# A change to a kernel

A Trainium2 kernel in raw Bass. Each change is traced through the code before it is run; then its result is given, and at the end why.

## The inputs

From the reference program:

~~~python
kernel_name = 'mk_decoder_preln_d2_seqx_r4_7cd703'
~~~

The reference program's inputs, by name, type and shape:

~~~text
x: float32 [16, 100, 256]
ctx_1024: float32 [16, 361, 256]
mask_BxSxS2_bk1: bool [16, 100, 361]
L0_attn_w_in: float32 [128, 256]
L0_attn_w_out: float32 [256, 128]
L0_attn_w_gate: float32 [256, 256]
L0_attn_b_gate: float32 [256]
L0_attn_log_decay: float32 [64]
L0_attn_frequency: float32 [64]
L0_attn_coupling: float32 [4, 16, 16]
L0_attn_w_mlp1: float32 [1024, 256]
L0_attn_b_mlp1: float32 [1024]
L0_attn_w_mlp2: float32 [256, 1024]
L0_attn_b_mlp2: float32 [256]
L0_attn_ln1_g: float32 [256]
L0_attn_ln1_b: float32 [256]
L0_attn_ln2_g: float32 [256]
L0_attn_ln2_b: float32 [256]
L0_xattn_Wq: float32 [256, 256]
L0_xattn_bq: float32 [256]
L0_xattn_Wk: float32 [256, 256]
L0_xattn_bk: float32 [256]
L0_xattn_Wv: float32 [256, 256]
L0_xattn_bv: float32 [256]
L0_xattn_Wo: float32 [256, 256]
L0_xattn_bo: float32 [256]
L0_ffn_group_centroids: float32 [8, 256]
L0_ffn_expert_centroids: float32 [32, 256]
L0_ffn_bias: float32 [32]
L0_ffn_wg: float32 [32, 256, 512]
L0_ffn_wu: float32 [32, 256, 512]
L0_ffn_wd: float32 [32, 512, 256]
L0_ffn_sg: float32 [256, 512]
L0_ffn_su: float32 [256, 512]
L0_ffn_sd: float32 [512, 256]
L1_attn_Wq: float32 [256, 256]
L1_attn_bq: float32 [256]
L1_attn_Wk: float32 [256, 256]
L1_attn_bk: float32 [256]
L1_attn_Wv: float32 [256, 256]
L1_attn_bv: float32 [256]
L1_attn_Wo: float32 [256, 256]
L1_attn_bo: float32 [256]
L1_xattn_Wq: float32 [256, 256]
L1_xattn_bq: float32 [256]
L1_xattn_Wk: float32 [256, 256]
L1_xattn_bk: float32 [256]
L1_xattn_Wv: float32 [256, 256]
L1_xattn_bv: float32 [256]
L1_xattn_Wo: float32 [256, 256]
L1_xattn_bo: float32 [256]
L1_ffn_gate_w: float32 [8, 256]
L1_ffn_gate_b: float32 [8]
L1_ffn_expert_bias: float32 [8]
L1_ffn_w1: float32 [8, 256, 1024]
L1_ffn_b1: float32 [8, 1024]
L1_ffn_w2: float32 [8, 1024, 256]
L1_ffn_b2: float32 [8, 256]
~~~

## The kernel

This version passes the check below. Parts that the changes do not touch are left out, as marked.

~~~python
from contextlib import contextmanager
import numpy as np
import concourse.bass as bass
from concourse import mybir
from concourse.alu_op_type import AluOpType as ALU
F32 = mybir.dt.float32
BF16 = mybir.dt.bfloat16
I32 = mybir.dt.int32
U32 = mybir.dt.uint32
U8 = mybir.dt.uint8
ACT = mybir.ActivationFunctionType
AX = mybir.AxisListType
P = 128
B, T, D = 16, 100, 256
G = 4
NG = B // G
GT = G * T
S2 = 361
H, DH = 16, 16
# ... lines 20 to 23 left out
NSTATE = 64
# ... lines 25 to 58 left out
START = {}
# ... lines 60 to 64 left out
SEGMENTS = [(0, START["x0_wk"][0]), (START["x0_wk"][0], START["x0_wq"][0]), (START["x0_wq"][0], TOTAL)]
BWIDTHS = [("ident_b", P), ("big_diag", G * T), ("head_sel", H), ("before", T), ("ones_b", T)]
BSTART = {}
# ... lines 68 to 74 left out
SHIFT_ROW = 6 * DH
# ... lines 76 to 93 left out
def host_layout(inp):
# ... lines 95 to 98 left out
    def row(v):
        return np.broadcast_to(v[None, :], (P, v.shape[0]))
# ... lines 101 to 105 left out
    by_dim = np.arange(D).reshape(2, H // 2, DH).transpose(0, 2, 1).reshape(-1)
    w_in_t = inp["L0_attn_w_in"].T
    bd = np.zeros((P, P), np.float32)
    for part in range(2):
        for h in range(4):
            at = part * NSTATE + 16 * h
            bd[at:at + 16, at:at + 16] = inp["L0_attn_coupling"][h]
# ... lines 113 to 165 left out
    head_sel = np.zeros((P, H), np.float32)
    for part in range(2):
        head_sel[SHIFT_ROW + part * H + np.arange(H), np.arange(H)] = 1.0
    before = np.zeros((P, T), np.float32)
    before[:T] = (t[:, None] < t[None, :])
    c = {"ident_b": np.eye(P), "big_diag": big.reshape(P, -1), "head_sel": head_sel,
# ... lines 172 to 174 left out
    return {
        "x": inp["x"],
        "ctx_t": ctx.reshape(B, S2, KD, P).transpose(0, 3, 2, 1),
        "mask": inp["mask_BxSxS2_bk1"],
# ... lines 179 to 188 left out
class Program:
    def __init__(self, nc, ins, out):
        self.nc = nc
        self.ins = ins
# ... lines 193 to 196 left out
        self.q_stack = [dram(f"q_stack_{l}", [2, 6, P, B, T], BF16) for l in range(3)]
        self.k_stack = [dram("k_stack_0", [B, 6, P, 2, S2], BF16), dram("k_stack_1", [2, 6, P, B, T], BF16),
# ... lines 199 to 219 left out
    def load_segment(self, engine, k):
        at, end = SEGMENTS[k]
        engine.dma_start(self.packed[:, at:end], self.ins["packed"][:, at:end]).then_inc(self.segment_in[k], 16)
    def w(self, name, k=None):
        at, width = START[name]
        ap = self.packed[:, at:at + width]
        return ap if k is None else ap.rearrange("p (k n) -> p k n", k=k)
    def c(self, name):
        at, width = BSTART[name]
        return self.consts[:, at:at + width]
# ... lines 230 to 235 left out
    def sbuf(name, shape, dt=F32):
        cm = nc.sbuf_tensor(f"{label}_{name}", shape, dt)
        cms.append(cm)
        return cm.__enter__()
# ... lines 240 to 248 left out
def stage_setup(prog):
    nc = prog.nc
    with stage(nc, "setup") as (sem, sbuf, psum):
# ... lines 252 to 265 left out
        with nc.Block() as block:
# ... lines 267 to 273 left out
            def _(v):
# ... lines 275 to 294 left out
                for table, by_pos in ((prog.rot_cos, halfa), (prog.rot_sin, sn)):
                    view = table[:].rearrange("p (g t) -> p g t", g=G)
                    for at in (0, CHUNK):
                        width = min(CHUNK, T - at)
                        step(nc.vector.tensor_copy(
                            view[:, :, at:at + width],
                            by_pos[:, 0:width].unsqueeze(1).broadcast_to([P, G, width])))
# ... lines 302 to 342 left out
def stage_mixer(prog):
# ... lines 344 to 346 left out
    LAYERS = ((0, "x0"), (2, "x1"))
    UNITS = G * len(LAYERS)
    STORED = len(K_PARTS) * 16
    with stage(nc, "mixer") as (sem, sbuf, psum):
# ... lines 351 to 400 left out
        def earlier(engine, semaphore, n, per=1):
            if not (isinstance(n, int) and n == 1):
                engine.wait_ge(semaphore, n * per - per)
        def wait_unit(engine, semaphore, n, u, back=0):
# ... lines 405 to 414 left out
        with nc.Block() as block:
            @block.sync
            def _(sp):
# ... lines 418 to 422 left out
                def step(n, n_next):
                    for u in range(UNITS):
                        layer, l = LAYERS[u % 2][0], u % 2
                        wait_unit(sp, v_part3, n, u)
                        dst = prog.k_stack[layer][bass.ds(n * G + (u // 2 - G), 1)]
                        for k, at, end, by in K_PARTS:
                            places = dst[:, at:end:by].rearrange("b g p m n -> p (b g) (m n)")
                            sp.dma_start(places, part[u % 4][:, k].rearrange("p m n -> p (m n)").unsqueeze(1)
                                         .broadcast_to(places.shape)
# ... lines 432 to 442 left out
            def _(ve):
# ... lines 444 to 463 left out
                def normalise(k, dst, src, n):
                    ve.wait_ge(g_rstd[k], n)
                    for j in range(G):
                        ins = nc.vector.tensor_scalar(dst[:, j, :], src[:, j, :], mv[:, k, j, 0:1],
# ... lines 468 to 481 left out
                def step(n, n_next):
# ... lines 483 to 503 left out
                    for h in range(2):
                        ins = nc.vector.tensor_tensor(
                            z[:, 2 * h:2 * h + 2, :], bank[4 + h][0:T, :].rearrange("p (g d) -> p g d", g=2),
                            prog.w("b_gate_row")[0:T].unsqueeze(1).broadcast_to([T, 2, D]), ALU.add)
# ... lines 508 to 551 left out
            def _(g):
# ... lines 553 to 570 left out
                def step(n, n_next):
# ... lines 572 to 578 left out
                    nc.gpsimd.tensor_tensor(base[:], base[:],
                                            prog.w("b_mlp2_row")[0:T].unsqueeze(1).broadcast_to([T, G, D]),
# ... lines 581 to 707 left out
def stage_queries(prog, layer, combine):
    nc = prog.nc
    with_keys = combine
    name = ("x0", "s", "x1")[layer]
    x_dram = prog.x_shared if combine else prog.x[(1, 3, 4)[layer]]
    KINDS = [("q", prog.q_stack[layer], Q_PARTS)]
    if with_keys:
        KINDS.append(("k", prog.k_stack[layer], K_PARTS))
    NK = len(KINDS)
    STORED = KD * len(Q_PARTS) * 16
    with stage(nc, f"queries{layer}") as (sem, sbuf, psum):
# ... lines 719 to 751 left out
        def earlier(engine, semaphore, n, per=1):
# ... lines 753 to 762 left out
        with nc.Block() as block:
            @block.sync
            def _(sp):
# ... lines 766 to 769 left out
                def step(n, n_next):
# ... lines 771 to 778 left out
                    for c, (_, stack, parts) in enumerate(KINDS):
                        sp.wait_ge(v_part3[c], n)
                        for m in range(KD):
                            for k, at, end, by in parts:
                                places = stack[m, at:end:by, :, bass.ds((n - 1) * G, G)].rearrange("g p b t -> p g (b t)")
                                sp.dma_start(places, part[c][:, k, m].unsqueeze(1).broadcast_to(places.shape)
# ... lines 785 to 791 left out
                for c in range(NK):
# ... lines 793 to 798 left out
            def _(ve):
# ... lines 800 to 846 left out
                def biased(n, c):
# ... lines 848 to 850 left out
                    for m in range(KD):
# ... lines 852 to 855 left out
                        for rot, (dst, table) in enumerate(((full[c], "rope_cos"), (turned[c], "rope_sin"))):
                            bias = prog.w(f"{name}_b{kind}" + ("_rot" if rot else ""))[:, m:m + 1]
                            ins = nc.vector.scalar_tensor_tensor(
                                dst[:, m, :].rearrange("p (g t) -> p g t", g=G),
                                banks_of(c, rot, m).rearrange("p (g t) -> p g t", g=G), bias,
                                prog.w(table).unsqueeze(1).broadcast_to([P, G, T]), ALU.add, ALU.mult)
# ... lines 862 to 878 left out
                def step(n, n_next):
# ... lines 880 to 889 left out
                    for c in range(NK):
# ... lines 891 to 912 left out
                        g.wait_ge(v_add[1][0], n - 1)
                    g.dma_start(left[:], group(x_dram, n)).then_inc(x_in, 16)
                def root(n):
                    g.wait_ge(v_stat, n)
                    nc.gpsimd.tensor_tensor(rstd[:], var[:], prog.half_neg[0:T, :], ALU.pow).then_inc(g_rstd, 1)
                if combine:
                    load(1)
                    gather(1, 0)
                    gather(1, 1)
                    for n in range(1, NG):
                        gather(n + 1, 0)
                        root(n)
                        load(n + 1)
                        gather(n + 1, 1)
                    root(NG)
                else:
                    with g.Fori(1, NG + 1) as i:
                        root(i)
            @block.scalar
            def _(act):
                def turn(n):
                    act.wait_ge(pe_xt, n)
                    if with_keys:
                        earlier(act, xt_stored, n, KD * 16)
                    nc.scalar.copy(xt[:, 0, :], bank[0][:, 0:GT]).then_inc(a_xt, 1)
                def step(n, n_next):
                    for c in range(NK):
                        act.wait_ge(full_ready[c], n)
                        earlier(act, stored[c], n, STORED)
                        nc.scalar.copy(part[c][:, 0], full[c][:]).then_inc(a_part1[c], 1)
                    for c in range(NK):
                        act.wait_ge(v_rest[c], n)
                        nc.scalar.copy(part[c][:, 1], rest[c][:]).then_inc(a_part2[c], 1)
                    if n_next is not None:
                        turn(n_next)
                run(act, turn, step)
            @block.tensor
            def _(pe):
                def turn(n):
                    pe.wait_ge(v_norm, n)
                    if with_keys:
                        earlier(pe, v_turn[1], n)
                    for c in range(KD):
                        for j in range(G):
                            ins = nc.tensor.transpose(bank[c][:, j * T:(j + 1) * T], xh[:, j, c * P:(c + 1) * P],
                                                      prog.w("ident")[0:T, 0:T])
                    ins.then_inc(pe_xt, 1)
                def step(n, n_next):
                    pe.wait_ge(a_xt, n)
                    pe.wait_ge(v_xt, n)
                    for c, (kind, _, _) in enumerate(KINDS):
                        earlier(pe, full_ready[c], n)
                        for rot in range(2 if with_keys else 1):
                            weights = prog.w(f"{name}_w{kind}" + ("_rot" if rot else ""), KD)
                            for m in range(KD):
                                for k in range(KD):
                                    ins = nc.tensor.matmul(banks_of(c, rot, m), weights[:, k, m * P:(m + 1) * P],
                                                           xt[:, k, :], start=(k == 0), stop=(k == KD - 1))
                        ins.then_inc(pe_k[c], 1)
                    if n_next is not None:
                        turn(n_next)
                run(pe, turn, step)
def stage_attention(prog, layer):
    nc = prog.nc
    name = ("x0", "s", "x1")[layer]
    masked = layer == 2
    NK = (S2, T, S2)[layer]
# ... lines 980 to 987 stand in the diff
    NPU = NQ * NKT
    HH = H // 2
    at_unit = {-(-(u + 1) * (NPU - (NKT > 1)) // NU) - 1: u for u in range(NU)}
    shift_by_vector = layer == 1
    if NKT > 1:
        LAST_AV, SHIFT_B, ROWS, TURN, OUT, SHIFT_A = 1, 2, 3, 5, 7, 9
        av_at = {3 * g + 4: g for g in range(NQ - 1)}
    else:
        LAST_AV, SHIFT_B, ROWS, TURN, OUT, SHIFT_A = 0, 0, 1, 2, 3, 3
        av_at = {g + 1: g for g in range(NQ - 1)}
    with stage(nc, f"attn{layer}") as (sem, sbuf, psum):
        def pair(label):
            return [sem(f"{label}{s}") for s in range(2)]
        half_in = [pair(f"half_in{h}_") for h in range(2)]
        src_in, x_in, mask_in = pair("src_in"), pair("x_in"), pair("mask_in")
        g_base, g_mask = pair("g_base"), pair("g_mask")
        pe_score, v_max = pair("pe_score"), pair("v_max")
        v_split = [pair(f"v_split{h}_") for h in range(2)]
        pe_shift = [pair(f"pe_shift{h}_") for h in range(2)]
        v_shift = [pair(f"v_shift{h}_") for h in range(2)]
        g_shift = [pair(f"g_shift{h}_") for h in range(2)]
        pe_val, v_val = pair("pe_val"), pair("v_val")
        pe_prob, a_prob = pair("pe_prob"), pair("a_prob")
        pe_av = pair("pe_av")
        a_acc = pair("a_acc")
        pe_rows, v_rows, pe_turn, v_turn, pe_out, v_out = (
            pair(n) for n in ("pe_rows", "v_rows", "pe_turn", "v_turn", "pe_out", "v_out"))
        v_link = [pair(f"v_link{k}_") for k in range(6)]
        stored, out_free = pair("stored"), pair("out_free")
# ... lines 1017 to 1024 stand in the diff
        xo = [sbuf(f"xo{s}", [T, D]) for s in range(2)]
        val = [sbuf(f"val{s}", [P, NKT, H, 2 * DH]) for s in range(2)]
        prob = sbuf("prob", [P, 2, NKT, GT])
        nmax = [sbuf(f"nmax{s}", [T, H]) for s in range(2)]
        split = [[sbuf(f"split{h}_{s}", [T, 2, H], BF16) for s in range(2)] for h in range(2)]
        shift = [sbuf(f"shift{h}", [P, T], BF16) for h in range(2)]
        acc = sbuf("acc", [P, GT])
        rden = sbuf("rden", [T, H])
        rows = sbuf("rows", [T, H, DH])
# ... lines 1034 to 1040 stand in the diff
        ps_misc = psum("ps_misc", [P, 512])
# ... lines 1042 to 1047 stand in the diff
            with engine.Fori(1, 7) as i:
                step(1, i, i, i + 1)
                step(0, i + 1, i, i + 1)
            step(1, 7, 7, 8)
            step(0, 8, 7, 8)
            step(1, 8, 8, None)
            tail(1, 8)
        with nc.Block() as block:
            @block.sync
# ... lines 1057 to 1068 stand in the diff
                def load_x(s, n):
                    sp.dma_start(xin[s][:], x_dram[bass.ds(seq(s, n), 1)].rearrange("b t d -> t (b d)")
                                 ).then_inc(x_in[s], 16)
                def load_mask(s, n):
                    sp.dma_start(mask8[s][:], prog.ins["mask"][bass.ds(seq(s, n), 1)].rearrange("b t n -> t (b n)")
                                 ).then_inc(mask_in[s], 16)
                def store(s, n):
                    sp.wait_ge(v_out[s], n)
                    sp.dma_start(out_dram[bass.ds(seq(s, n), 1)].rearrange("b t d -> t (b d)"), xo[s][:]
                                 ).then_inc(stored[s], 16)
                    sp.wait_ge(stored[s], n * 16)
                    sp.sem_inc(out_free[s], 1)
                def step(s, n, n_prev, n_next, more=True):
                    if more:
                        if masked:
                            sp.wait_ge(g_mask[s], n)
                            load_mask(s, n + 1)
                        sp.wait_ge(pe_val[s], n * NKT)
                        load_src(s, n + 1)
                        sp.wait_ge(g_base[s], n)
                        load_x(s, n + 1)
                        sp.wait_ge(pe_prob[s], n * NPU - NPU // 2)
                        load_half(s, n + 1, 0)
                    if n_prev is not None:
                        store(1 - s, n_prev)
                    if more:
                        sp.wait_ge(pe_prob[s], n * NPU)
                        load_half(s, n + 1, 1)
                for s in range(2):
                    sp.sem_inc(out_free[s], 1)
                    load_half(s, 1, 0)
                    if masked:
                        load_mask(s, 1)
                    load_half(s, 1, 1)
                    load_src(s, 1)
                    load_x(s, 1)
                step(0, 1, None, 1)
                with sp.Fori(1, 7) as i:
                    step(1, i, i, i + 1)
                    step(0, i + 1, i, i + 1)
                step(1, 7, 7, 8)
                step(0, 8, 7, 8, more=False)
                step(1, 8, 8, None, more=False)
                store(1, 8)
            @block.tensor
            def _(pe):
                def score_unit(s, n, u, n_cur):
                    if u == 0 or u == NU // 2:
                        pe.wait_ge(half_in[2 * u // NU][s], n * 32)
                    if u == 0 and masked:
                        pe.wait_ge(g_mask[s], n)
                    if u >= 2:
                        pe.wait_ge(v_max[s], n * NU - NU + u - 1)
                    elif n_cur is not None:
                        pe.wait_ge(v_val[1 - s], n_cur)
# ... lines 1124 to 1134 stand in the diff
                    pe.wait_ge(src_in[s], n * 16)
                    for t, (at, rows_) in enumerate(KEYS):
                        if t % 2 == 0:
                            pe.wait_ge(v_max[s], n * NU - (1 if len(KEYS) > 2 and t < 2 else 0))
                        for k in range(KD):
                            ins = nc.tensor.matmul(ps_score[0:rows_, t, 0:D], src[s][:, k, at:at + rows_],
                                                   prog.w(f"{name}_wv", KD)[:, k, :], start=(k == 0), stop=(k == KD - 1))
                        ins.then_inc(pe_val[s], 1)
                def shift_rows(s, n, h):
                    pe.wait_ge(v_split[h][s], n)
                    nc.tensor.transpose(ps_misc[:].bitcast(BF16)[SHIFT_ROW:P, 0:T],
                                        split[h][s][:].rearrange("t a h -> t (a h)"), ident_b[0:T, 0:T]
# ... lines 1147 to 1153 stand in the diff
                        pe.wait_ge((v_shift if shift_by_vector else g_shift)[2 * k // NPU][s], n)
                    if k >= 2:
                        pe.wait_ge(a_prob[s], n * NPU - NPU + k - 1)
                    elif n_prev is not None:
# ... lines 1158 to 1170 stand in the diff
                    if q4 == 0:
                        pe.wait_ge(v_val[s], n)
                        if n_prev is not None:
                            pe.wait_ge(a_acc[1 - s], n_prev)
                    for t, (_, rows_) in enumerate(KEYS):
                        pe.wait_ge(a_prob[s], n * NPU + (q4 * NKT + t + 1 - NPU))
                        for j in range(G):
                            ins = nc.tensor.matmul(ps_acc[32 * j:32 * j + 32, q4 * T:(q4 + 1) * T],
                                                   val[s][0:rows_, t, q4 * G + j, :],
                                                   prob[0:rows_, q4 % 2, t, j * T:(j + 1) * T],
                                                   start=(t == 0), stop=(t == NKT - 1))
                    ins.then_inc(pe_av[s], 1)
                def to_rows(s, n):
                    pe.wait_ge(a_acc[s], n)
                    for q4 in range(NQ):
                        ins = nc.tensor.transpose(ps_misc[0:T, q4 * P:(q4 + 1) * P], acc[:, q4 * T:(q4 + 1) * T], ident)
                    ins.then_inc(pe_rows[s], 1)
                def turn(s, n):
                    pe.wait_ge(v_rows[s], n)
                    for k in range(KD):
                        ins = nc.tensor.transpose(ps_misc[:, k * T:(k + 1) * T],
                                                  rows[:].rearrange("t h d -> t (h d)")[:, k * P:(k + 1) * P],
                                                  ident[0:T, 0:T])
                    ins.then_inc(pe_turn[s], 1)
                def project(s, n):
                    pe.wait_ge(v_turn[s], n)
                    for k in range(KD):
                        ins = nc.tensor.matmul(ps_misc[0:T, 0:D], turned[:, k, :], prog.w(f"{name}_wo", KD)[:, k, :],
                                               start=(k == 0), stop=(k == KD - 1))
                    ins.then_inc(pe_out[s], 1)
                def head(s, n, n_cur):
                    for u in range(NU):
                        score_unit(s, n, u, n_cur)
                    shift_rows(s, n, 0)
                    values(s, n)
                def step(s, n, n_prev, n_next):
                    for k in range(NPU):
                        prob_unit(s, n, k, n_prev)
                        if k == LAST_AV and n_prev is not None:
                            weigh_values(1 - s, n_prev, NQ - 1, None)
                        if k in av_at:
                            weigh_values(s, n, av_at[k], n_prev)
                        if k == SHIFT_B:
                            pe.wait_ge(v_shift[0][s], n)
                            shift_rows(s, n, 1)
                        if n_prev is not None:
                            if k == ROWS:
                                pe.wait_ge(v_shift[1][s], n)
                                to_rows(1 - s, n_prev)
                            if k == TURN:
                                turn(1 - s, n_prev)
                            if k == OUT:
                                project(1 - s, n_prev)
                        if n_next is not None:
                            if k in at_unit:
                                score_unit(1 - s, n_next, at_unit[k], n)
                            if k == SHIFT_A:
                                if n_prev is not None:
                                    pe.wait_ge(v_out[1 - s], n_prev)
                                else:
                                    pe.wait_ge(v_shift[1][s], n)
                                shift_rows(1 - s, n_next, 0)
                    if n_next is not None:
                        values(1 - s, n_next)
                def tail(s, n):
                    weigh_values(s, n, NQ - 1, None)
                    pe.wait_ge(v_out[1 - s], n)
                    to_rows(s, n)
                    turn(s, n)
                    project(s, n)
                pe.wait_ge(consts_set, 1)
                run(pe, head, step, tail)
            @block.scalar
            def _(act):
                def step(s, n, n_prev, n_next):
                    for k in range(NPU):
                        q4, t = k // NKT, k % NKT
                        rows_ = KEYS[t][1]
                        act.wait_ge(pe_prob[s], n * NPU - NPU + k + 1)
                        if t == 0:
                            if q4 >= 2:
                                act.wait_ge(pe_av[s], n * NQ - NQ + q4 - 1)
                            elif n_prev is not None:
                                act.wait_ge(pe_av[1 - s], n_prev * NQ + q4 - 1)
                        nc.scalar.activation(prob[0:rows_, q4 % 2, t, :], ps_prob[k % 2][0:rows_, 0:GT], ACT.Exp,
                                             scale=DH ** -0.5).then_inc(a_prob[s], 1)
                        if k == LAST_AV and n_prev is not None:
                            tail(1 - s, n_prev)
                def tail(s, n):
                    act.wait_ge(pe_av[s], n * NQ)
                    nc.scalar.copy(acc[:], ps_acc[:, 0:GT]).then_inc(a_acc[s], 1)
                run(act, lambda *a: None, step, tail)
            @block.vector
            def _(ve):
                def score_unit(s, n, u):
                    ve.wait_ge(pe_score[s], n * NU - NU + u + 1)
                    scores = ps_score[0:T, (u % 2) * 2:(u % 2) * 2 + 2, 0:HB * NK].rearrange("p b (h n) -> p b h n", h=HB)
                    nc.vector.tensor_reduce(nmax[s][:, u * 2 * HB:(u + 1) * 2 * HB].rearrange("p (b h) -> p b h", b=2),
                                            scores, AX.X, ALU.max, negate=True).then_inc(v_max[s], 1)
                    if (u + 1) % (NU // 2) == 0:
                        split_shift(s, n, (u + 1) * 2 // NU - 1)
                def split_shift(s, n, h):
                    here = nmax[s][:, h * HH:(h + 1) * HH]
                    ve.wait_ge(v_max[s], n * NU - NU + (h + 1) * NU // 2)
                    if masked:
                        nc.vector.tensor_scalar(here, here, -FLOOR, None, ALU.min).then_inc(v_link[h][s], 1)
                        ve.wait_ge(v_link[h][s], n)
                    nc.vector.tensor_copy(split[h][s][:, 0, h * HH:(h + 1) * HH], here).then_inc(v_link[2 + h][s], 1)
                    ve.wait_ge(v_link[2 + h][s], n)
                    nc.vector.tensor_tensor(split[h][s][:, 1, h * HH:(h + 1) * HH], here,
                                            split[h][s][:, 0, h * HH:(h + 1) * HH], ALU.subtract
                                            ).then_inc(v_split[h][s], 1)
                def shift_rows(s, n, h):
# ... lines 1284 to 1290 stand in the diff
                        return
                    nc.vector.tensor_copy(shift[h][SHIFT_ROW:P, :], ps_misc[:].bitcast(BF16)[SHIFT_ROW:P, 0:T]
                                          ).then_inc(v_shift[h][s], 1)
                def values(s, n):
                    for t, (_, rows_) in enumerate(KEYS):
                        ve.wait_ge(pe_val[s], n * NKT - (NKT - 1 - t))
                        ins = nc.vector.tensor_tensor(
                            val[s][0:rows_, t, :, 0:DH], ps_score[0:rows_, t, 0:D].rearrange("p (h d) -> p h d", h=H),
                            prog.w(f"{name}_bv_row")[0:rows_].rearrange("p (h d) -> p h d", h=H), ALU.add)
                    ins.then_inc(v_val[s], 1)
                def to_rows(s, n):
                    ve.wait_ge(pe_rows[s], n)
                    heads = ps_misc[0:T, :].rearrange("p (h d) -> p h d", h=H)
                    nc.vector.reciprocal(rden[:], heads[:, :, DH]).then_inc(v_link[4][s], 1)
                    ve.wait_ge(v_link[4][s], n)
                    nc.vector.tensor_tensor(rows[:], heads[:, :, 0:DH], rden[:].unsqueeze(2).broadcast_to([T, H, DH]),
                                            ALU.mult).then_inc(v_rows[s], 1)
                def turn(s, n):
                    ve.wait_ge(pe_turn[s], n)
                    nc.vector.tensor_copy(turned[:].rearrange("p k t -> p (k t)"), ps_misc[:, 0:KD * T]
                                          ).then_inc(v_turn[s], 1)
                def project(s, n):
                    ve.wait_ge(g_base[s], n)
                    ve.wait_ge(out_free[s], n)
                    ve.wait_ge(pe_out[s], n)
                    nc.vector.tensor_tensor(xo[s][:], ps_misc[0:T, 0:D], base[s][:], ALU.add).then_inc(v_out[s], 1)
                def head(s, n, _):
                    for u in range(NU):
                        score_unit(s, n, u)
                    shift_rows(s, n, 0)
                    values(s, n)
                def step(s, n, n_prev, n_next):
                    for k in range(NPU):
                        if k == SHIFT_B:
                            shift_rows(s, n, 1)
                        if n_prev is not None:
                            if k == ROWS:
                                to_rows(1 - s, n_prev)
                            if k == TURN:
                                turn(1 - s, n_prev)
                            if k == OUT:
                                project(1 - s, n_prev)
                        if n_next is not None:
                            if k in at_unit:
                                score_unit(1 - s, n_next, at_unit[k])
                            if k == SHIFT_A:
                                shift_rows(1 - s, n_next, 0)
                    if n_next is not None:
                        values(1 - s, n_next)
                def tail(s, n):
                    to_rows(s, n)
                    turn(s, n)
                    project(s, n)
# ... lines 1344 to 1349 stand in the diff
                ve.wait_ge(consts_set, 1)
                run(ve, head, step, tail)
            @block.gpsimd
            def _(g):
                def shift_rows(s, n, h, before):
                    if shift_by_vector:
                        return
# ... lines 1357 to 1363 stand in the diff
                    if before is not None:
                        g.wait_ge(*before)
                    if not (isinstance(n, int) and n == 1):
                        g.wait_ge(v_out[s], n - 1)
                    g.wait_ge(x_in[s], n * 16)
                    nc.gpsimd.tensor_tensor(base[s][:], xin[s][:], prog.w(f"{name}_bo_row")[0:T], ALU.add
                                            ).then_inc(g_base[s], 1)
                def set_mask(s, n, n_prev, before):
                    if before is not None:
                        g.wait_ge(*before)
                    if n_prev is not None:
# ... lines 1375 to 1381 stand in the diff
                    set_base(s, n, (g_mask[s], n) if masked else None)
                    shift_rows(s, n, 0, (g_base[s], n))
                def step(s, n, n_prev, n_next):
                    masks = masked and n_next is not None
                    if masks:
                        set_mask(1 - s, n_next, n_prev, (g_shift[0][s], n))
                    shift_rows(s, n, 1, (g_mask[1 - s], n_next) if masks else (g_shift[0][s], n))
                    if n_next is not None:
                        set_base(1 - s, n_next, (g_base[s], n) if shift_by_vector else (g_shift[1][s], n))
                        shift_rows(1 - s, n_next, 0, (g_base[1 - s], n_next))
                for s in range(2):
                    nc.gpsimd.memset(k_sb[s][SHIFT_ROW:P], 1.0).then_inc(ones_set, 1)
                    g.wait_ge(ones_set, s + 1)
                run(g, head, step, lambda *a: None)
def stage_route0(prog):
    nc = prog.nc
    x_dram = prog.x[2]
    NM = HID // P
    NC_ = E0 + NGRP
    with stage(nc, "route0") as (sem, sbuf, psum):
        x_in, v_stat, g_rstd, v_norm = sem("x_in"), sem("v_stat"), sem("g_rstd"), sem("v_norm")
        v_link = [sem(f"v_link{k}") for k in range(30)]
        v_front = [sem(f"v_front{k}") for k in range(2)]
        pe_xt, a_xt, v_xt = sem("pe_xt"), sem("a_xt"), sem("v_xt")
        v_square, g_length = sem("v_square"), sem("g_length")
        pe_logits, v_logits = sem("pe_logits"), sem("v_logits")
        v_gap, a_exp = sem("v_gap"), sem("a_exp")
        v_hot, pe_pos, v_apart, v_rows = sem("v_hot"), sem("pe_pos"), sem("v_apart"), sem("v_rows")
        pe_up = [sem(f"pe_up{m}") for m in range(NM)]
        a_up = [sem(f"a_up{m}") for m in range(NM)]
        v_up = [sem(f"v_up{m}") for m in range(NM)]
        pe_down, v_out = sem("pe_down"), sem("v_out")
        rows_stored, stored, res_in, v_spread = sem("rows_stored"), sem("stored"), sem("res_in"), sem("v_spread")
        zero_set, zeroed, ids_set = sem("zero_set"), sem("zeroed"), sem("ids_set")
        scattered, g_ready = sem("scattered"), sem("g_ready")
        xg = sbuf("xg", [T, G, D])
        xr = sbuf("xr", [T, G, D])
        stats = sbuf("stats", [T, G, 6])
        mv = sbuf("mv", [T, G, 2])
        var = sbuf("var", [T, G])
        rstd = sbuf("rstd", [T, G])
        xf = sbuf("xf", [T, G, D])
        sq = sbuf("sq", [T, G, D])
        xt = sbuf("xt", [P, KD, GT])
        length = sbuf("length", [T, 4, G])
        sc = sbuf("sc", [T, G, NC_])
        gtop = sbuf("gtop", [T, G, 8])
        gidx = sbuf("gidx", [T, G, 8], U32)
        gidf = sbuf("gidf", [T, G, 8])
        geq = sbuf("geq", [T, G, 4, NGRP])
        gsel = sbuf("gsel", [T, G, NGRP])
        gneg = sbuf("gneg", [T, G, NGRP])
        es = sbuf("es", [T, G, E0])
        etop = sbuf("etop", [T, G, 8])
        eidx = sbuf("eidx", [T, G, 8], U32)
        eidf = sbuf("eidf", [T, G, 8])
        gap = sbuf("gap", [T, G, TOPK])
        esum = sbuf("esum", [T, 2, G])
        gates = sbuf("gates", [T, G, TOPK])
        hot = sbuf("hot", [T, G, TOPK, E0])
        any_hot = sbuf("any_hot", [T, G, E0], BF16)
        prior = sbuf("prior", [T, E0], BF16)
        prior_add = sbuf("prior_add", [T, E0])
        prod = sbuf("prod", [T, G, TOPK, E0])
        pos = sbuf("pos", [T, G, TOPK])
        keep = sbuf("keep", [T, G, TOPK])
        rowf = sbuf("rowf", [T, 2, G, TOPK])
        row_put = sbuf("row_put", [T, G * TOPK], I32)
# ... lines 1450 to 1458 left out
        def earlier(engine, semaphore, n, per=1):
# ... lines 1460 to 1469 left out
        with nc.Block() as block:
# ... lines 1471 to 1510 left out
            def _(ve):
# ... lines 1512 to 1543 left out
                def step(n, n_next):
# ... lines 1545 to 1560 left out
                    link_apart(nc.vector.tensor_tensor(sc[:], bank[2][0:T, 0:G * NC_].rearrange("p (g c) -> p g c", g=G),
                                                 length[:, 2, :].unsqueeze(2).broadcast_to([T, G, NC_]), ALU.mult))
# ... lines 1563 to 1567 left out
                    link(nc.vector.tensor_tensor(
                        es[:], sc[:, :, 0:E0], prog.w("f0_bias_row")[0:T].unsqueeze(1).broadcast_to([T, G, E0]), ALU.add))
                    link(nc.vector.tensor_copy(gidf[:], gidx[:]))
                    link(nc.vector.tensor_tensor(
                        geq[:], prog.w("iota_e")[0:T, 0:NGRP].unsqueeze(1).unsqueeze(1).broadcast_to([T, G, 4, NGRP]),
                        gidf[:, :, 0:4].unsqueeze(3).broadcast_to([T, G, 4, NGRP]), ALU.is_equal))
# ... lines 1574 to 1576 left out
                    link(nc.vector.tensor_tensor(
                        es[:].rearrange(per_group, n=NGRP), es[:].rearrange(per_group, n=NGRP),
                        gsel[:].rearrange("p g n -> p (g n)").unsqueeze(2).broadcast_to([T, G * NGRP, E0 // NGRP]),
                        ALU.mult))
                    link_apart(nc.vector.tensor_tensor(
                        es[:].rearrange(per_group, n=NGRP), es[:].rearrange(per_group, n=NGRP),
                        gneg[:].rearrange("p g n -> p (g n)").unsqueeze(2).broadcast_to([T, G * NGRP, E0 // NGRP]),
# ... lines 1584 to 1590 left out
                    nc.vector.tensor_tensor(gap[:], etop[:, :, 0:TOPK],
                                            etop[:, :, 0:1].broadcast_to([T, G, TOPK]), ALU.subtract).then_inc(v_gap, 1)
                    gated(0)
                    link(nc.vector.tensor_copy(eidf[:], eidx[:]))
                    link(nc.vector.tensor_tensor(
                        hot[:], prog.w("iota_e")[0:T].unsqueeze(1).unsqueeze(1).broadcast_to([T, G, TOPK, E0]),
                        eidf[:, :, 0:TOPK].unsqueeze(3).broadcast_to([T, G, TOPK, E0]), ALU.is_equal))
# ... lines 1598 to 1600 left out
                    def rows():
# ... lines 1602 to 1604 left out
                        link(nc.vector.tensor_tensor(gates[:], gates[:],
                                                     esum[:, 1, :].unsqueeze(2).broadcast_to([T, G, TOPK]), ALU.mult))
                        ve.wait_ge(pe_pos, n)
                        nc.vector.tensor_reduce(prior_add[:], any_hot[:].rearrange("p g e -> p e g"), AX.X, ALU.add)
                        link(nc.vector.tensor_tensor(
                            prod[:], hot[:],
                            bank[3][0:T, 0:G * E0].rearrange("p (g e) -> p g e", g=G).unsqueeze(2)
                            .broadcast_to([T, G, TOPK, E0]), ALU.mult))
# ... lines 1613 to 1694 left out
                                nc.tensor.matmul(out, prog.c("before")[0:T, :], any_hot[:, j, :], start=True, stop=False)
# ... lines 1696 to 1710 left out
def stage_experts0(prog):
# ... lines 1712 to 1715 left out
    with stage(nc, "experts0") as (sem, sbuf, psum):
# ... lines 1717 to 1743 left out
        def earlier(engine, semaphore, n, per=1):
# ... lines 1745 to 1751 left out
        with nc.Block() as block:
            @block.sync
            def _(sp):
                sp.dma_start(ids[:], prog.row_token[0:SLOTS0].rearrange("(c p) o -> c (p o)", p=HALF)
                             ).then_inc(ids_in, 16)
                def body(n, last):
                    for s in range(2):
                        e = n * 2 + (s - 2)
                        earlier(sp, pe_up[NM - 1][s], n)
                        for k, (dst, name) in enumerate(((wg, "wg"), (wu, "wu"))):
                            sp.dma_start(dst[s][:], prog.ins[name][bass.ds(e, 1)].rearrange("e p k h -> p (e k) h")
# ... lines 1763 to 1879 left out
def stage_route1(prog):
    nc = prog.nc
    x_dram = prog.x[5]
    with stage(nc, "route1") as (sem, sbuf, psum):
# ... lines 1884 to 1917 left out
        def earlier(engine, semaphore, n, per=1):
# ... lines 1919 to 1926 left out
        with nc.Block() as block:
# ... lines 1928 to 1965 left out
            def _(pe):
# ... lines 1967 to 1981 left out
                for at, name in enumerate(("ones_b", "before")):
                    ins = nc.tensor.matmul(bank[3][0:T, at * B * E1:(at + 1) * B * E1], prog.c(name)[0:T, :],
# ... lines 1984 to 1986 left out
            def _(ve):
# ... lines 1988 to 2013 left out
                def step(n, n_next):
# ... lines 2015 to 2026 left out
                    link(nc.vector.tensor_tensor(
                        logits[:], bank[2][0:T, 0:G * E1].rearrange("p (g e) -> p g e", g=G),
                        prog.w("f1_gate_b_row")[0:T].unsqueeze(1).broadcast_to([T, G, E1]), ALU.add))
                    link(nc.vector.tensor_tensor(
                        logits[:], logits[:], prog.w("f1_ebias_row")[0:T].unsqueeze(1).broadcast_to([T, G, E1]),
# ... lines 2032 to 2046 left out
                    nc.vector.tensor_tensor(
                        hot[:, bass.ds((n - 1) * G, G), :],
                        prog.w("iota_e")[0:T, 0:E1].unsqueeze(1).broadcast_to([T, G, E1]),
                        argf[:, :, 0:1].broadcast_to([T, G, E1]), ALU.is_equal).then_inc(v_hot, 1)
# ... lines 2051 to 2058 left out
                def by_expert(at):
                    return bank[3][0:T, at * B * E1:(at + 1) * B * E1].rearrange("t (b e) -> t e b", b=B)
# ... lines 2061 to 2064 left out
                step(nc.vector.tensor_tensor(
                    full[:], upto[:, :, B - 1:B].broadcast_to([T, E1, MAX_E1_TILES]),
# ... lines 2067 to 2072 left out
                step(nc.vector.tensor_tensor(start[:], start[:], first[:].unsqueeze(2).broadcast_to([T, E1, B]), ALU.add))
# ... lines 2074 to 2078 left out
                step(nc.vector.tensor_tensor(
                    past[:], ends[:].unsqueeze(1).broadcast_to([T, TILES1, E1]),
                    prog.w("tile_no")[0:T].unsqueeze(2).broadcast_to([T, TILES1, E1]), ALU.is_le))
# ... lines 2082 to 2084 left out
def stage_experts1(prog):
# ... lines 2086 to 2089 left out
    with stage(nc, "experts1") as (sem, sbuf, psum):
# ... lines 2091 to 2108 left out
        def earlier(engine, semaphore, n, per=1):
# ... lines 2110 to 2116 left out
        with nc.Block() as block:
            @block.sync
            def _(sp):
                def body(n, last):
                    for s in range(2):
# ... lines 2122 to 2133 left out
                        sp.dma_start(b2[s][:], prog.ins["b2"][bass.ds(e, 1)].broadcast_to([P, D])
# ... lines 2135 to 2252 left out
    prog = Program(nc, ins, out)
    stage_setup(prog)
    stage_mixer(prog)
    stage_queries(prog, 0, combine=False)
# ... lines 2257 to 2259 left out
    stage_queries(prog, 1, combine=True)
    stage_attention(prog, 1)
    stage_queries(prog, 2, combine=False)
# ... lines 2263 to 2272 left out
    ins = {name[3:]: nc.dram_tensor(name, a.shape, mybir.dt.from_np(a.dtype), kind="ExternalInput").ap()
           for name, a in arrays.items()}
# ... lines 2275 to 2278 left out
~~~

## The check

Each version is built for the chip and then run in the instruction-level simulator with its race detector on. The run must end, and the outputs must be finite and agree with the reference within bounds. A version can fail by a data race, a semaphore race, a deadlock, NaN or inf, wrong values, a read of memory that it has not written, or a refusal by the build. The simulator fills memory that was never written with NaN and refuses most reads of bytes that still belong to an earlier tile. The race detector takes semaphore waits and drains, with what follows from them, as order. Queue order serves between TensorE's matmuls and transposes, except in the row-tile case below; on another engine it does not order a compute instruction's write after an earlier compute instruction's read, whatever the distance. It also counts as data races, when nothing orders them, two engines on one PSUM bank and 32-partition quadrant, reads included; two matmuls from different row tiles of one tiling mode into one bank and quadrant; and two Pool instructions in which different Q7 cores both read or both write the same 16 partitions, the cores being counted from each operand's start partition. A wait on an engine's compute instruction covers its earlier compute instructions. Most reads of SBUF or PSUM bytes last written under another tensor's name are refused, padding included.

## Change 1, to the kernel above

~~~diff
--- before.py
+++ after.py
@@ -980,8 +980,10 @@
     x_dram, out_dram = prog.x[(1, 3, 4)[layer]], prog.x[(2, 4, 5)[layer]]
     v_src = prog.xn_t if layer == 1 else prog.ins["ctx_t"]
     NKT = -(-NK // P)
-    size = -(-NK // NKT)
-    KEYS = [(k * size, min(size, NK - k * size)) for k in range(NKT)]
+    KEYS = [(k * P, min(P, NK - k * P)) for k in range(NKT)]
+    Q_WIDE = (H // 2 - 1) * T + P
+    K_WIDE = (H // 2 - 1) * NK + NKT * P
+    M_WIDE = NKT * P
     HB = min(512 // NK, 4)
     NU = H // (2 * HB)
     NQ = H // G
@@ -1017,8 +1019,8 @@
         consts_set = sem("consts_set")
         ones_set = sem("ones_set")
         g_order = sem("g_order")
-        q_sb = [sbuf(f"q{s}", [P, 2, HH, T], BF16) for s in range(2)]
-        k_sb = [sbuf(f"k{s}", [P, 2, HH, NK], BF16) for s in range(2)]
+        q_sb = [sbuf(f"q{s}", [P, 2, Q_WIDE], BF16) for s in range(2)]
+        k_sb = [sbuf(f"k{s}", [P, 2, K_WIDE], BF16) for s in range(2)]
         src = [sbuf(f"src{s}", [P, KD, NK]) for s in range(2)]
         xin = [sbuf(f"xin{s}", [T, D]) for s in range(2)]
         base = [sbuf(f"base{s}", [T, D]) for s in range(2)]
@@ -1034,7 +1036,7 @@
         turned = sbuf("turned", [P, KD, T])
         if masked:
             mask8 = [sbuf(f"mask8_{s}", [T, NK], U8) for s in range(2)]
-            mask = [sbuf(f"mask{s}", [T, NK], BF16) for s in range(2)]
+            mask = [sbuf(f"mask{s}", [T, M_WIDE], BF16) for s in range(2)]
         ps_score = psum("ps_score", [P, 4, 512])
         ps_prob = [psum(f"ps_prob{k}", [P, 512]) for k in range(2)]
         ps_acc = psum("ps_acc", [P, 512])
@@ -1042,6 +1044,8 @@
         ident, ident_b = prog.w("ident"), prog.c("ident_b")
         def seq(s, n):
             return n * 2 + (s - 2)
+        def by_head(tile, h, n):
+            return tile[:, h, 0:HH * n].rearrange("p (h n) -> p h n", h=HH)
         def run(engine, head, step, tail):
             head(0, 1, None)
             step(0, 1, None, 1)
@@ -1057,12 +1061,12 @@
             def _(sp):
                 def load_half(s, n, h):
                     b = seq(s, n)
-                    for dst, stack, of_context in ((q_sb[s], prog.q_stack[layer], False),
-                                                   (k_sb[s], prog.k_stack[layer], layer != 1)):
+                    for dst, n_cols, stack, of_context in ((q_sb[s], T, prog.q_stack[layer], False),
+                                                           (k_sb[s], NK, prog.k_stack[layer], layer != 1)):
                         rows_of = (stack[bass.ds(b, 1), :, :, h].rearrange("b g (d h) n -> (b g d) h n", h=HH)
                                    if of_context else
                                    stack[h, :, :, bass.ds(b, 1)].rearrange("g (d h) b t -> (g d) h (b t)", h=HH))
-                        sp.dma_start(dst[0:SHIFT_ROW, h], rows_of).then_inc(half_in[h][s], 16)
+                        sp.dma_start(by_head(dst, h, n_cols)[0:SHIFT_ROW], rows_of).then_inc(half_in[h][s], 16)
                 def load_src(s, n):
                     sp.dma_start(src[s][:], v_src[bass.ds(seq(s, n), 1)].rearrange("b p k n -> p (b k) n")
                                  ).then_inc(src_in[s], 16)
@@ -1124,11 +1128,13 @@
                     for j in range(2):
                         for hh in range(HB):
                             h = (u * 2 + j) * HB + hh
-                            out = ps_score[0:T, (u % 2) * 2 + j, hh * NK:(hh + 1) * NK]
+                            out = ps_score[:, (u % 2) * 2 + j, hh * NK:(hh + 1) * NK]
+                            at_q, at_k = h % HH * T, h % HH * NK
                             if masked:
-                                nc.tensor.matmul(out, prog.c("big_diag")[0:T, 0:T], mask[s][:], start=True, stop=False)
-                            ins = nc.tensor.matmul(out, q_sb[s][0:SHIFT_ROW, h // HH, h % HH, :],
-                                                   k_sb[s][0:SHIFT_ROW, h // HH, h % HH, :],
+                                nc.tensor.matmul(out, prog.c("big_diag")[0:T, 0:P], mask[s][:, 0:NK],
+                                                 start=True, stop=False)
+                            ins = nc.tensor.matmul(out, q_sb[s][0:SHIFT_ROW, h // HH, at_q:at_q + P],
+                                                   k_sb[s][0:SHIFT_ROW, h // HH, at_k:at_k + NK],
                                                    start=not masked, stop=True)
                     ins.then_inc(pe_score[s], 1)
                 def values(s, n):
@@ -1147,7 +1153,7 @@
                                         ).then_inc(pe_shift[h][s], 1)
                 def prob_unit(s, n, k, n_prev):
                     q4, t = k // NKT, k % NKT
-                    at, rows_ = KEYS[t]
+                    at = KEYS[t][0]
                     if k % (NPU // 2) == 0:
                         if isinstance(n, int):
                             pe.wait_ge(ones_set, 2)
@@ -1158,13 +1164,14 @@
                         pe.wait_ge(a_prob[1 - s], n_prev * NPU + k - 1)
                     out = ps_prob[k % 2]
                     if masked:
-                        nc.tensor.matmul(out[0:rows_, 0:GT], mask[s][:, at:at + rows_], prog.c("big_diag")[0:T, :],
+                        nc.tensor.matmul(out[:, 0:GT], mask[s][:, at:at + P], prog.c("big_diag")[0:T, :],
                                          start=True, stop=False)
                     for j in range(G):
                         h = q4 * G + j
-                        ins = nc.tensor.matmul(out[0:rows_, j * T:(j + 1) * T],
-                                               k_sb[s][:, h // HH, h % HH, at:at + rows_],
-                                               q_sb[s][:, h // HH, h % HH, :], start=not masked,
+                        at_q, at_k = h % HH * T, h % HH * NK + at
+                        ins = nc.tensor.matmul(out[:, j * T:(j + 1) * T],
+                                               k_sb[s][:, h // HH, at_k:at_k + P],
+                                               q_sb[s][:, h // HH, at_q:at_q + T], start=not masked,
                                                stop=not masked or j == G - 1)
                     ins.then_inc(pe_prob[s], 1)
                 def weigh_values(s, n, q4, n_prev):
@@ -1284,7 +1291,7 @@
                     ve.wait_ge(pe_shift[h][s], n)
                     if shift_by_vector:
                         nc.vector.tensor_tensor(
-                            q_sb[s][SHIFT_ROW:P, h],
+                            by_head(q_sb[s], h, T)[SHIFT_ROW:P],
                             ps_misc[:].bitcast(BF16)[SHIFT_ROW:P, 0:T].unsqueeze(1).broadcast_to([32, HH, T]),
                             prog.c("head_sel")[SHIFT_ROW:P, h * HH:(h + 1) * HH].unsqueeze(2).broadcast_to([32, HH, T]),
                             ALU.mult).then_inc(v_shift[h][s], 1)
@@ -1344,6 +1351,10 @@
                 for s in range(2):
                     nc.vector.memset(val[s][:, :, :, DH:DH + 1], 1.0)
                     nc.vector.memset(val[s][:, :, :, DH + 1:], 0.0)
+                    nc.vector.memset(q_sb[s][0:SHIFT_ROW, :, HH * T:], 0.0)
+                    nc.vector.memset(k_sb[s][0:SHIFT_ROW, :, HH * NK:], 0.0)
+                    if masked:
+                        nc.vector.memset(mask[s][:, NK:], 0.0)
                     for h in range(2):
                         ins = nc.vector.memset(split[h][s][:], 0.0)
                 ins.then_inc(consts_set, 1)
@@ -1357,7 +1368,7 @@
                     g.wait_ge(*before)
                     g.wait_ge(v_shift[h][s], n)
                     nc.gpsimd.tensor_tensor(
-                        q_sb[s][SHIFT_ROW:P, h], shift[h][SHIFT_ROW:P, :].unsqueeze(1).broadcast_to([32, HH, T]),
+                        by_head(q_sb[s], h, T)[SHIFT_ROW:P], shift[h][SHIFT_ROW:P, :].unsqueeze(1).broadcast_to([32, HH, T]),
                         prog.c("head_sel")[SHIFT_ROW:P, h * HH:(h + 1) * HH].unsqueeze(2).broadcast_to([32, HH, T]),
                         ALU.mult).then_inc(g_shift[h][s], 1)
                 def set_base(s, n, before):
@@ -1375,7 +1386,7 @@
                         g.wait_ge(pe_prob[s], n_prev * NPU)
                     g.wait_ge(mask_in[s], n * 16)
                     g.sem_inc(g_order, 1)
-                    nc.gpsimd.tensor_copy(mask[s][:], mask8[s][:]).then_inc(g_mask[s], 1)
+                    nc.gpsimd.tensor_copy(mask[s][:, 0:NK], mask8[s][:]).then_inc(g_mask[s], 1)
                 def head(s, n, _):
                     if masked:
                         set_mask(s, n, None, None)
~~~

### Trace

1. The diff, hunk by hunk.
- Sizes: `KEYS` cuts at 128 instead of an even split; `Q_WIDE`, `K_WIDE` and `M_WIDE` are new.
- Tiles: `q_sb` and `k_sb` become flat per half with a tail. `mask` gets a tail.
- `by_head` gives the head view of a half; the `load_half` DMAs write through it.
- `score_unit`: stationary q is 128 columns wide and the output covers all partitions of `ps_score`; the mask matmul likewise.
- `prob_unit`: stationary k and mask are 128 wide, with output `out[:, ...]` in `ps_prob`.
- Vector and Pool shift writes go through `by_head`.
- Vector memsets fill the tails before `consts_set`.
- Pool mask copy is limited to `0:NK`.

2. Numbers. Layers 0 and 2: NK = 361, NKT = 3, KEYS = (0,128), (128,128), (256,105); 128+128+105 = 361. HB = min(512//361, 4) = 1, NU = 8, NQ = 4, NPU = 12. Q_WIDE = 7*100+128 = 828. K_WIDE = 7*361+384 = 2911. M_WIDE = 384. Layer 1: NK = 100, NKT = 1, KEYS = (0,100), K_WIDE = 828, HB = 4, NU = 2, NPU = 4. Leftover names: `size` has no use left in the stage, and `rows_` is gone from `prob_unit` with all of its uses replaced. Names close.

3. Do the score slices stay inside their half? `at_q = h % HH * T`: h=0 reads 0:128, h=3 reads 300:428, h=7 reads 700:828. The last equals Q_WIDE. `at_k:at_k + NK` for h=7 is 2527:2888. No slice crosses to the other half, so `half_in[2 * u // NU]` at u=0 and u=NU//2 still covers the right DMA. The window beyond a head holds the next head's q, loaded by the same DMA.

4. Do the prob slices? h=7, t=2: at_k = 2527+256 = 2783, end 2911 = K_WIDE. h=3, t=2: 1083+256 = 1339 to 1467, which takes 23 columns of head 4. Layer 1, h=7: 700:828. Moving q is `at_q:at_q + T`, at most 800. All in bounds.

5. Who writes each read byte of q? Rows 0:96, columns 0:800: the DMA, with `sp.dma_start(by_head(dst, h, n_cols)[0:SHIFT_ROW], rows_of)`. Rows 0:96, columns 800:828: `nc.vector.memset(q_sb[s][0:SHIFT_ROW, :, HH * T:], 0.0)`. Rows 96:128, columns 0:800: the Vector or Pool multiply. Rows 96:128, columns 800:828 have no writer. Does anything read them? The only wide q read is `q_sb[s][0:SHIFT_ROW, h // HH, at_q:at_q + P]`, limited to rows 0:96. The full-row q read ends at column 800. The unwritten corner is never touched.

6. The same for k. The prob matmul reads all 128 rows up to column 2911. Rows 0:96, columns 2888:2911 come from the Vector memset. Rows 96:128 come from `nc.gpsimd.memset(k_sb[s][SHIFT_ROW:P], 1.0)`, which names the whole free extent, tail included. Both halves are covered by the `:` in the middle. In layer 1, `HH * NK:` is 800:828, also set.

7. The mask: `mask[s][:, at:at + P]` for t=2 reads 256:384. Columns 0:361 are from Pool's copy, 361:384 from `nc.vector.memset(mask[s][:, NK:], 0.0)`, for both s. The tile has T rows and the matmul contracts over T rows, matching `big_diag[0:T, ...]`. `big_diag` is G*T = 400 wide, so `0:P` is inside it. In the score, `mask[s][:, 0:NK]` is 361 moving columns, the same as q·k.

8. Are the tail memsets ordered before PE? They stand before the split memsets in the same loop, and the last carries `ins.then_inc(consts_set, 1)`. PE begins with `pe.wait_ge(consts_set, 1)`, and a wait on an engine's compute instruction covers its earlier compute instructions. The Pool ones are awaited by `pe.wait_ge(ones_set, 2)` in the first prob unit of slot 0, which covers both slots; score matmuls do not read rows 96:128.

9. Do the memsets race with the first DMAs, which run at once? The DMA for q covers columns 0:800 of rows 0:96, the memset 800:828. k: 0:2888 against 2888:2911. Pool memset rows 96:128 against Vector rows 0:96. Mask: columns 0:361 against 361:384. All disjoint in bytes. Later Vector writes into q touch rows 96:128 only. Nothing overlaps.

10. Reload races. A wider read could outlive the wait that frees its buffer. Half 0 is reloaded after `pe_prob[s] >= n * NPU - NPU // 2`. For n=1, layer 0, that is 6: units 0..5 are q4 = 0,1, heads 0..7, all of half 0. Their extra columns are in half 0 too. Half 1 waits for 12. The scores for (s,n) precede these probs on PE, and matmuls complete in program order as the Trainium skill's TensorE page states. The mask is rewritten after `pe_prob[s] >= n_prev * NPU`, which covers every mask read of that round. Last trips (n=8) issue no reload.

11. Are PSUM quadrants newly touched? Score outputs were 100 rows, reaching partition 99 in quadrant 3; now 128 rows, the same four quadrants. Prob outputs were 121 or 100 rows, also four quadrants. Vector reads 0:T of the score and ScalarE reads 0:rows_ (128, 128, 105), each behind `pe_score` and `pe_prob` as before. Banks are unchanged, so no new bank pair arises.

12. Accumulation flags. In a masked score, the mask matmul with start covers the same [128, 361] region as the following stop matmul. In prob, the mask matmul covers `out[:, 0:GT]` and the four head matmuls add on exactly those columns and partitions. Unmasked heads each use start and stop on their own columns, one after another, so a cleared bit never belongs to an open group.

13. Do surplus rows reach a result? Score rows 100..127 hold the next head's q or zeros, and `tensor_reduce` reads `ps_score[0:T, ...]`. Prob rows 105..127 at t=2 are not exponentiated: `ps_prob[k % 2][0:rows_, 0:GT]` with rows_ = 105. `weigh_values` contracts over `0:rows_` of both `val` and `prob`. Surplus values are finite sums of written data, so no NaN appears on the way.

14. Do values agree with the new split? `src[s][:, k, at:at + rows_]` ends at 256+105 = 361; the output is `ps_score[0:rows_, t, 0:D]`, then `val[s][0:rows_, t]`. Each t uses its own bank, as before. Key i of chunk t in `val` is context row 128t+i, and prob row i at t is k column at+i: matched. The ones column of `val` is set on all partitions. The softmax sum is only regrouped.

15. Operand legality. The stationary is 128 columns, the moving at most 400 and the output under 512 fp32. bf16 offsets such as 361 elements are 2-byte aligned, which the SBUF page of the Trainium skill allows. Memsets start at partition 0. `by_head` takes a contiguous 0:800 or 0:2888 and splits by 8 evenly; slicing rows afterwards gives [96,8,n] and [32,8,100], equal to the sources. The row counts 128, 105 and 100 all use the full row tile at partition 0.

16. Space: q grows 112 B per tile, k 92 B, mask 46 B, about 500 B per partition in all. The total cannot be formed because `packed` is left out; growth is small. No semaphore is added and no count changes, since DMAs and increments per step are the same, so deadlock has no new source.

17. Forecast. The riskiest new access is the prob read of `k_sb[s][:, h // HH, at_k:at_k + P]` at h=7, t=2, columns 2888:2911; the Vector tail memset behind `consts_set` and the Pool memset of rows 96:128 behind `ones_set` close it. No step leaves a fault standing; a pass is expected.

Verdict before the run: it passes the check (chance of passing: 93 in 100).

### Result

The version failed with a data race.

~~~text
RaceCondition: Single-core race (core 0)
WRITE(attn0_k0) without proper synchronization with prior op WRITE(attn0_k0) which is DVE instruction #387, but this WRITE is only synchronized with DVE instructions through #383. The current op is SDMA packets on HWDGE queue of SP (qSPDynamicHW) engines 0,1,2,3,4,5,6,7,8,9,10,11,12,13,14,15 (#139 on engine 0).
The two writes touch different bytes of one aligned 4-byte SBUF block, which the hardware read-modify-writes as a unit.
Prior Instruction I-3640 : DVE Memset out=[dt.bfloat16@attn0_k0_set+2888:[[5822, 96], [2911, 2], [1, 23]]] mode=Const constant=0 
Current Instruction I-2073 :  SP DMACopy out=[dt.bfloat16@attn0_k0_set+2911:[[5822, 96], [361, 8], [1, 361]]] in=[dt.bfloat16@k_stack_0_set+361:[[722, 768], [1, 1], [1, 361]]] queue=qSPDynamicHW mode=Copy oob_is_err=True cce_op=AluOpType.bypass single_packet=False ant_dge_precooked=False  update:S[attn0_half_in1_0]+=16
~~~

## Trying a fix

The DMA into k slot 0 starts at element 2911 and is ordered only after DVE #383, not after DVE #387, the memset of elements 2888 to 2910. `K_WIDE` is 7*361 + 384 = 2911, odd, so half 1 starts at byte 5822. Its first bf16 element shares an aligned 4-byte block with element 2910. Half 1's own tail, from 2911 + 2888 = 5799, shares a block with its last DMA element. The new `K_WIDE` and the tail memset set this off. An even width separates both pairs and leaves the loads free of a wait. In the mask, Pool copies 0:361 while Vector fills from 361, and 360 and 361 share a block. Padding cannot move that boundary, so this fix also orders the two, with Pool waiting for `consts_set`.

~~~diff
--- before.py
+++ after.py
@@ -983,5 +983,5 @@
     KEYS = [(k * P, min(P, NK - k * P)) for k in range(NKT)]
     Q_WIDE = (H // 2 - 1) * T + P
-    K_WIDE = (H // 2 - 1) * NK + NKT * P
+    K_WIDE = (H // 2 - 1) * NK + NKT * P + NK % 2
     M_WIDE = NKT * P
     HB = min(512 // NK, 4)
@@ -1404,4 +1404,5 @@
                     nc.gpsimd.memset(k_sb[s][SHIFT_ROW:P], 1.0).then_inc(ones_set, 1)
                     g.wait_ge(ones_set, s + 1)
+                g.wait_ge(consts_set, 1)
                 run(g, head, step, lambda *a: None)
 def stage_route0(prog):
~~~

`K_WIDE` becomes 2912 for layers 0 and 2 and stays 828 for layer 1. The k tails then start at 2888 and 5800 and the second half at 2912, all even; q has 800 and 828. The longer memset also fills element 2911. Pool's wait puts the first mask copy after Vector's fill, and Vector needs nothing from Pool to raise `consts_set`, so no cycle arises. Space grows by 4 bytes per k tile. A fault hidden in the later stages remains the main risk. Chance of passing: 90 in 100.

The patched version passed the check.

The pass confirms that the even `K_WIDE` clears the reported k race; the patched version was not run on a chip. The padding cures it without new order. No run reported the mask pair, whose two writers are engines. The reported message does not call for Pool's wait for `consts_set`: its writers are a DVE memset and a DMA, the mask's are two engines. The wait is unconditional, so Pool also gives up its early start in layers 0 and 1, which have no mask.

## Why change 1 failed

The message supplies the deciding rule: an engine's write and a DMA's write into one aligned 4-byte SBUF block, with no order between them, race even when no byte is shared. Before the change each half held 8 × 361 = 2888 elements, 5776 bytes, a multiple of 4, and had no tail memset. On a chip, a lost update could damage head 8's first key element; whether it would is unclear, as this was not run there.

The trace in hindsight. Step 9 went wrong. It asked the right question about memset against first DMA, then closed on "All disjoint in bytes", comparing only the same half: "k: 0:2888 against 2888:2911". It never set the half 0 tail against half 1's DMA, nor asked at what granularity writes collide. Within half 1 the same boundary collides too, since it falls at the odd element 5799. Step 2 had already computed the odd width.

Step 15 called the 2-byte offsets aligned. That settles operand legality, not unordered neighbouring writers. Step 17's forecast was wrong: the waits that it names order the matmul reads, not the DMA's write against the memset.

Step 9's mask line is a different case from the reported one: columns 360 and 361 lie in one block, bytes 720 to 723, but their writers are two engines, Pool and Vector, with no printed wait between them for the first copy into slot 0 in the failing version. The first copy into slot 1 was already ordered, through Pool's wait for `v_shift`. The patched version orders them, but no run reported that pair. Step 16's byte growth holds for layer 2, the only layer with a mask; in layer 1 the k tile grows by 112 B, not 92 B. Step 11 leaves out the old third chunk of 361 - 242 = 119 rows, which also reaches all four quadrants, so its conclusion holds.

To carry over. When an engine and a DMA without order between them write neighbouring bytes of SBUF, compute the boundary in bytes and check that it is a multiple of 4, including the boundary between one half's tail and the next half's start. Where it is not, move the boundary, order the two writes or give both regions to one writer.
